# A change to a kernel

A Trainium2 kernel in raw Bass. Each change is traced through the code before it is run; then its result is given, and at the end why.

## The inputs

The reference program's inputs, by name, type and shape:

~~~text
L0_attn_hidden_states: float32 [8, 256, 256]
L0_attn_w_qkv: float32 [256, 768]
L0_attn_b_qkv: float32 [768]
L0_attn_w_proj: float32 [256, 256]
L0_attn_b_proj: float32 [256]
L0_ffn_router_w: float32 [256, 64]
L0_ffn_router_bias: float32 [64]
L0_ffn_wg: float32 [64, 256, 64]
L0_ffn_wu: float32 [64, 256, 64]
L0_ffn_wd: float32 [64, 64, 256]
L0_ffn_swg: float32 [2, 256, 256]
L0_ffn_swu: float32 [2, 256, 256]
L0_ffn_swd: float32 [2, 256, 256]
L1_attn_W_in: float32 [9248, 256]
L1_attn_conv_w: float32 [512, 1, 4]
L1_attn_conv_b: float32 [512]
L1_attn_A_log: float32 [32]
L1_attn_D_param: float32 [512]
L1_attn_dt_bias: float32 [32]
L1_attn_W_out: float32 [256, 512]
L1_ffn_W0: float32 [1024, 256]
L1_ffn_bias0: float32 [1024]
L1_ffn_W1: float32 [256, 1024]
L1_ffn_bias1: float32 [256]
~~~

## The kernel

This version passes the check below. Parts that the changes do not touch are left out, as marked.

~~~python
from contextlib import ExitStack
import concourse.bass as bass
from concourse import mybir
F32 = mybir.dt.float32
F32R = mybir.dt.float32r
BF16 = mybir.dt.bfloat16
F16 = mybir.dt.float16
ALU = mybir.AluOpType
ACT = mybir.ActivationFunctionType
AX = mybir.AxisListType
P = 128
D = 256
KD = D // P
B, S = 8, 256
NT = B * S // P
TOK = B * S
EPS = 1e-5
NH, HD = 16, 16
FE, TOPK = 64, 4
BIG = 3.0e38
SH, SHD, SN = 32, 16, 128
# ... lines 22 to 24 left out
NCH = TOK // CHUNK
TPC = CHUNK // P
# ... lines 27 to 30 left out
class Chip:
    def __init__(self, nc):
        self.nc, self.count = nc, 0
        self.bank, self.held, self.kept = 0, [[], []], 0
    def next_stage(self):
        self.bank = 1 - self.bank
# ... lines 37 to 51 left out
    def memory(self, ctx):
        def sb(name, shape, dt=F32):
            self.count += 1
            return ctx.enter_context(self.nc.sbuf_tensor(f"{name}_{self.count}", shape, dt))
        def pb(name, shape):
            self.count += 1
            return ctx.enter_context(self.nc.psum_tensor(f"{name}_{self.count}", shape, F32))
        return sb, pb
# ... lines 60 to 81 left out
VW = 2 * HD
FRONT = NT // NCH
FSEQS = FRONT // 2
def stage_front(chip, x, xh, xl, ident, vpad, qk_dram, stack, consts, ins):
    nc = chip.nc
    chip.next_stage()
    NB = 2 * KD
    STEPS = NCH * NB
    PARTBUFS = 3
    with ExitStack() as ctx:
        sb, pb = chip.memory(ctx)
# ... lines 93 to 106 left out
        turned = [pb(f"turned{n}", [P, KD, S]) for n in range(2)]
        pq = [pb(f"pq{n}", [P, CHUNK]) for n in range(3)]
        pv = [pb(f"pv{n}", [P, D]) for n in range(2)]
# ... lines 110 to 121 left out
        def tiles(g):
            return slice(g * FRONT, (g + 1) * FRONT)
# ... lines 124 to 127 left out
        with nc.Block() as block:
            @block.sync
            def _(sp):
# ... lines 131 to 140 left out
                for n in range(STEPS):
# ... lines 142 to 153 left out
                for m in range(STEPS - PARTBUFS, STEPS):
# ... lines 155 to 262 left out
            def _(dve):
# ... lines 264 to 295 left out
                def keep(t):
# ... lines 297 to 302 left out
                    for odd in range(2):
                        at = odd * (VW + HD)
                        last = nc.vector.tensor_tensor(pairs[:, :, at:at + HD], heads(pv[t % 2][:], odd),
# ... lines 306 to 327 left out
HALF = NH // 2
UNITS = 2 * B
# ... lines 330 to 335 left out
S_BANKS, T_BANKS = 3, 2
# ... lines 337 to 343 left out
NE = 64
RAWS = 1 + SHARED
FIRST_HIGH, FIRST_LOW = 2 - HALF, 14
EARLY_NORMS = 2
Y_STATS, Y_MEASURE, X_STATS, X_MEASURE = 5, 8, 10, 12
Y_SCALE, ROWS = 9, 13
def chunk_at(block, first):
    g, at = divmod(block - first, 4)
    return g if at == 0 and 0 <= g < EARLY_NORMS else None
def measure(nc, link, norms, kind, tiles):
    moments = norms["moments"]
    for i in tiles:
        last = nc.vector.bn_aggr(moments[:, kind, i, :], norms["stats"][:, kind, i, :])
    link(last)
    part = slice(tiles.start, tiles.stop)
    nc.vector.tensor_scalar(norms["negmean"][:, kind, part], moments[:, kind, part, 0], -1.0, None, ALU.mult)
    return nc.vector.tensor_scalar(norms["var"][:, kind, part], moments[:, kind, part, 1], EPS, None, ALU.add)
def spread(nc, link, norms, kind, tiles):
    part = slice(tiles.start, tiles.stop)
    rstd = norms["rstd"][:, kind, part]
    link(nc.gpsimd.tensor_tensor(rstd, norms["var"][:, kind, part], norms["power"][:], ALU.pow))
    return nc.gpsimd.tensor_tensor(norms["shift"][:, kind, part], norms["negmean"][:, kind, part], rstd, ALU.mult)
# ... lines 366 to 368 left out
def load_stack(sp, qk_dram, stack, in_loaded, u):
    seq, k = u // 2, u % 2
    for side in range(2):
        for run in RUNS:
            r, z, at = run[side]
            src = qk_dram[side, k, seq, at:at + z - r, :, :]
            sp.dma_start(stack[r * HD:z * HD, u % ROOM, side, :, :].rearrange("p j l -> p (j l)"),
                         src.rearrange("r (c j) l -> (r c) (j l)", c=HD)).then_inc(in_loaded[u % ROOM], 16)
def stage_attention(chip, x, vpad, qk_dram, stack, consts, router, y, rows, norms, ident, blank, fill, xs_clear, ins):
    nc = chip.nc
    chip.next_stage()
    STEPS = UNITS * HALF
    LOADS = 2 * len(RUNS)
    with ExitStack() as ctx:
        sb, pb = chip.memory(ctx)
# ... lines 384 to 393 left out
        ps = [pb(f"ps{n}", [P, 512]) for n in range(S_BANKS)]
        pst = [pb(f"pst{n}", [P, 512]) for n in range(T_BANKS)]
        po = [pb(f"po{n}", [P, 2, S]) for n in range(2)]
        misc = pb("misc", [P, 512])
# ... lines 398 to 410 left out
        def tiles(g):
            return range(g * TPC, (g + 1) * TPC)
# ... lines 413 to 420 left out
        with nc.Block() as block:
            @block.sync
            def _(sp):
# ... lines 424 to 427 left out
                def place(u):
                    sp.wait_ge(max_split, u + 1)
                    for part in range(PARTS):
                        row = stack[SHIFT + part:SHIFT + part + 1, u % ROOM, 0, :, :]
                        sp.dma_start(row.rearrange("p j (t l) -> p (j t) l", l=P),
                                     short[:, part, :]).then_inc(shift_loaded[u % 2], 16)
# ... lines 434 to 440 left out
                for name in ("bias", "sums", "places"):
# ... lines 442 to 453 left out
            def _(pool):
# ... lines 455 to 473 left out
                for u in range(UNITS + 2):
# ... lines 475 to 481 left out
                    if g is not None:
                        part = slice(g * TPC, (g + 1) * TPC)
                        pool.wait_ge(y_scaled, g + 1)
                        nc.gpsimd.tensor_tensor(flat(x[:, part, :]), flat(x[:, part, :]), flat(y[:, part, :]),
# ... lines 486 to 491 left out
            def _(pe):
                pe.wait_ge(loaded, 6 * 16)
                pe.wait_ge(ones_set, 2)
                def scores(n):
# ... lines 496 to 501 left out
                    dst = ps[n % S_BANKS]
                    nc.tensor.matmul(dst[:, 0:P], q[:, 0:P], k[:, 0:P], start=True, stop=True)
                    nc.tensor.matmul(dst[:, P:3 * P], q[:, P:S], k, start=True, stop=True,
                                     skip_group_check=True).then_inc(scored, 1)
                def scores_turned(n):
# ... lines 507 to 513 left out
                    nc.tensor.matmul(dst[:, 0:S], k[:, 0:P], q, start=True, stop=False, skip_group_check=True)
                    nc.tensor.matmul(dst[:, 0:P], identb[:], mask[:], start=False, stop=True,
                                     skip_group_check=True)
                    nc.tensor.matmul(dst[:, S:3 * P], k[:, P:S], q[:, P:S], start=True, stop=False,
                                     skip_group_check=True)
                    nc.tensor.matmul(dst[:, S:3 * P], identb[:], mask[:], start=False, stop=True,
                                     skip_group_check=True).then_inc(turned, 1)
                def values(u):
# ... lines 522 to 525 left out
                    for odd in range(2):
                        for m, (lo, col) in enumerate(((0, 0), (P, S))):
                            for side in range(2):
                                for g in range(QUADS):
                                    h = k * HALF + 2 * g + odd
                                    left_side = (vpad[:, 2 * seq + m, h * VW:(h + 1) * VW], ones[:, odd, :])[side]
                                    last = nc.tensor.matmul(
# ... lines 533 to 535 left out
                                        skip_group_check=True)
# ... lines 537 to 545 left out
                def project(seq):
# ... lines 547 to 550 left out
                    for t in range(2):
                        for k in range(KD):
                            last = nc.tensor.matmul(misc[:, t * D:(t + 1) * D], oT[:, seq % 2, k, t * P:(t + 1) * P],
                                                    wproj[:, k, :], start=(k == 0), stop=(k == KD - 1),
                                                    skip_group_check=True)
                    last.then_inc(projected, 1)
                for i in range(-LEAD * HALF, LAST_ADD):
                    n = i + LEAD * HALF
                    if n < STEPS:
                        scores(n)
                    if 0 <= i < STEPS:
# ... lines 562 to 571 left out
            def _(act):
# ... lines 573 to 587 left out
                for i in range(-LEAD * HALF, STEPS + 2 * HALF):
                    n = i + LEAD * HALF
                    if 0 <= i < STEPS:
# ... lines 591 to 607 left out
            def _(dve):
                def maxima(n):
# ... lines 610 to 614 left out
                    src, dst = ps[n % S_BANKS], masked[:, n % 2, :]
# ... lines 616 to 632 left out
                def add(seq):
                    dve.wait_ge(projected, seq + 1)
                    nc.vector.tensor_tensor(y[:, 2 * seq:2 * seq + 2, :], misc[:].rearrange("p (t n) -> p t n", n=D),
                                            bproj[:].unsqueeze(1).broadcast_to([P, 2, D]), ALU.add
# ... lines 637 to 642 left out
                def block_norms(at):
                    seq = (at - Y_STATS) // 2
                    if (at - Y_STATS) % 2 == 0 and 0 <= seq < 2 * EARLY_NORMS:
# ... lines 646 to 649 left out
                    g = chunk_at(at, Y_MEASURE)
                    if g is not None:
                        measure(nc, link, norms, OF_Y, tiles(g)).then_inc(y_measured, 1)
                    g = chunk_at(at, X_STATS)
                    if g is not None:
                        dve.wait_ge(x_added, g + 1)
                        for m in tiles(g):
                            last = nc.vector.bn_stats(norms["stats"][:, OF_X, m, :], x[:, m, :])
                        link(last)
                    g = chunk_at(at, X_MEASURE)
                    if g is not None:
                        measure(nc, link, norms, OF_X, tiles(g)).then_inc(x_measured, 1)
                dve.wait_ge(loaded, 6 * 16)
                for i in range(-LEAD * HALF, LAST_ADD + 1):
                    n = i + LEAD * HALF
                    if n < STEPS:
                        maxima(n)
                    u = i // HALF - 2
                    if i % HALF == AT_BLOCK and 0 <= u < UNITS:
                        for half in range(2):
                            invert(u, half)
                        normalise(u)
                        block_norms(u + 2)
                    if i % HALF == AT_BLOCK + 1 and FIRST_LOW <= i // HALF < FIRST_LOW + RAWS:
                        low(i // HALF - FIRST_LOW)
# ... lines 675 to 684 stand in the diff
SLOT_TILES = NE + OVER
SLOT_ROWS = SLOT_TILES * P
BLANK = 8
BLANKS = SLOT_TILES // BLANK
QUAD = 4
SWIRL = 1
NQ = SLOT_TILES // QUAD
COPIES = 3 * QUAD
DEEP = 3
AHEAD = 4
IN_FLIGHT = 2
WEXP = D + P
U32 = mybir.dt.uint32
I32 = mybir.dt.int32
def stage_moe(chip, begun, router, spare, x, rows, norms, xh, xl, y, ident, xs, ys, t, ins):
    with ExitStack() as same:
        ahead = {"weights": chip.memory(same)[0]("weights", [P, NE, WEXP])}
    ahead["xg"] = rows[:, 0:DEEP * QUAD, :].rearrange("p (n s) d -> p n s d", s=QUAD)
    ahead["rest"] = flat(rows[:, DEEP * QUAD:, :])
    ahead["x_loaded"] = [chip.kept_sem("x_loaded") for _ in range(DEEP)]
    ahead["w_loaded"] = [chip.kept_sem("w_ahead") for _ in range(AHEAD)]
    with ExitStack() as room:
        chip.memory(room)[0]("held", [P, AHEAD * QUAD, WEXP])
        stage_route(chip, x, rows, norms, xh, xl, y, ident, xs, t, ahead, router, ins)
    begun.close()
    with ExitStack() as room:
        chip.memory(room)[0]("taken", [P, NE, WEXP])
        stage_slots(chip, spare, ident, xs, ys, ahead, t, ins)
def quad_rows(dram, g):
    return dram[g * QUAD * P:(g + 1) * QUAD * P, :].rearrange("(p s) d -> p s d", s=QUAD)
def load_quad(sp, xs, ahead, g):
    sp.dma_start(ahead["xg"][:, g % DEEP, :, :], quad_rows(xs, g)).then_inc(ahead["x_loaded"][g % DEEP], 16)
def load_experts(sp, ahead, ins, q, done):
    sp.dma_start(ahead["weights"][:, q * QUAD:(q + 1) * QUAD, :], ins["expert_quads"][q, :, :, :]).then_inc(done, 16)
# ... lines 719 to 725 stand in the diff
    with ExitStack() as ctx:
        sb, pb = chip.memory(ctx)
        logit = sb("logit", [P, NT, NE])
        ranked = sb("ranked", [P, NT, NE + TOPK])
        best = sb("best", [P, NT, 8])
        left = sb("left", [P, NT, NE + TOPK])
        chosen = sb("chosen", [P, NT, NE], BF16)
        expd = sb("expd", [P, NT, NE])
        moved = sb("moved", [P, NT, NE])
        place = sb("place", [P, NT, NE])
        last4 = sb("last4", [P, NT, 8])
        top = sb("top", [P, NT])
        total = sb("total", [P, NT])
        inv = sb("inv", [P, NT])
        count_i = sb("count_i", [P, NE], I32)
        tiles_i = sb("tiles_i", [P, NE], I32)
        scan = sb("scan", [P, 2, 2 * NE])
        table = sb("table", [P, PARTIES + 1, 4, NE])
        row = sb("row", [P, 6, NE])
        until = sb("until", [P, PARTIES, NE])
        before = sb("before", [P, PARTIES, NE])
        own = sb("own", [P, 2])
        own_i = sb("own_i", [P, 2], I32)
        spot = sb("spot", [P, 3, NT, TOPK], U32)
        gate = sb("gate", [P, 2, CHUNK])
# ... lines 751 to 757 stand in the diff
        acc = [pb(f"acc{n}", [P, 2, D]) for n in range(2)]
        turned = [acc[0][:], acc[1][:], pg[0][:].rearrange("p (k l) -> p k l", l=S)]
        logits = [bank[:, 0:TPC * NE].rearrange("p (i e) -> p i e", e=NE) for bank in (pu, pg[1])]
        chain, pool_link = chip.sem("router_chain"), chip.sem("pool_link")
        var_ready, rstd_ready, y_scaled = chip.sem("var_ready"), chip.sem("rstd_ready"), chip.sem("y_scaled")
        xn_ready, xn_turned = chip.sem("xn_ready"), chip.sem("xn_turned")
        hi_ready, lo_ready, logits_out = chip.sem("hi_ready"), chip.sem("lo_ready"), chip.sem("logits_out")
        logits_done = chip.sem("logits_done")
        shifted, exp_done = chip.sem("shifted"), chip.sem("exp_done")
        chosen_done, ranks_done = chip.sem("chosen_done"), chip.sem("ranks_done")
        owner_found, owner_turned, owner_out = (chip.sem(n) for n in ("owner_found", "owner_turned", "owner_out"))
        slots_ready, scattered = chip.sem("slots_ready"), [chip.kept_sem("scattered") for _ in range(IN_FLIGHT)]
        gate_done, up_done, silu_done = chip.sem("gate_done"), chip.sem("up_done"), chip.sem("silu_done")
        prod_done, hi_done, lo_done = chip.sem("prod_done"), chip.sem("hi_done"), chip.sem("lo_done")
        down_done, y_out = chip.sem("down_done"), chip.sem("y_out")
        def tiles(g):
            return slice(g * TPC, (g + 1) * TPC)
        def normed(kind, g):
            return NORM_ORDER.index((kind, g)) + 1
        with nc.Block() as block:
# ... lines 778 to 786 left out
            def _(pool):
# ... lines 788 to 792 left out
                for g in range(EARLY_NORMS, NCH):
                    deviations(OF_Y, g)
                for g in range(NCH):
                    pool.wait_ge(slots_ready, g + 1)
                    for i in range(g * TPC, (g + 1) * TPC):
                        for k in range(TOPK):
                            n = i * TOPK + k
                            if n == BEFORE_ROWS:
                                for late in range(EARLY_NORMS, NCH):
# ... lines 802 to 808 left out
            def _(pe):
                def turn(g):
                    for b in (2 * g, 2 * g + 1):
                        if g >= EARLY_NORMS:
                            pe.wait_ge(xn_ready, b - 2 * EARLY_NORMS + 1)
                        if b >= len(turned):
                            pe.wait_ge(lo_ready, b - len(turned) + 1)
                        for n in range(2):
                            for k in range(KD):
                                last = nc.tensor.transpose(turned[b % len(turned)][:, k, n * P:(n + 1) * P],
                                                           rows[:, 2 * b + n, k * P:(k + 1) * P], ident[:])
                        last.then_inc(xn_turned, 1)
                parts = [(a, w, k) for k in range(KD) for a, w in ((xh, wh), (xh, wl), (xl, wh))]
                def score(g):
                    if g >= 2:
                        pe.wait_ge(logits_out, g - 1)
                    for i in range(TPC):
                        if i % 2 == 0:
                            pe.wait_ge(lo_ready, 2 * g + i // 2 + 1)
                        t0 = (g * TPC + i) * P
                        for m, (a, w, k) in enumerate(parts):
                            last = nc.tensor.matmul(logits[g % 2][:, i, :], a[:, k, t0:t0 + P], w[:, k, :],
# ... lines 831 to 853 stand in the diff
                    rank(g)
# ... lines 855 to 862 stand in the diff
                turn(3)
                score(3)
                place_chunk(2)
                place_chunk(3)
                pe.wait_ge(logits_out, NCH)
                def hidden(bank, s, col, c, done):
                    tok = bass.ts(c, CHUNK)
                    terms = [(w, a, k) for k in range(KD) for w, a in ((sh, xh), (sh, xl), (sl, xh))]
                    for m, (w, a, k) in enumerate(terms):
                        last = nc.tensor.matmul(bank[:], w[:, s, col + k * P:col + (k + 1) * P], a[:, k, tok],
                                                start=(m == 0), stop=(m == len(terms) - 1))
                    last.then_inc(done, 1)
                def down(c, s):
                    pe.wait_ge(lo_done, c * SHARED + (s + 1))
                    if s == 0:
                        after(pe, y_out, c)
                    for i in range(TPC):
                        for m, (a, w) in enumerate(((hh, sh), (hh, sl), (hl, sh))):
                            last = nc.tensor.matmul(acc[i // 2][:, i % 2, :], a[:, s % 2, i * P:(i + 1) * P],
                                                    w[:, s, 2 * D:3 * D], start=(s == 0 and m == 0 and i % 2 == 0),
                                                    stop=(s == SHARED - 1 and m == 2), skip_group_check=True)
# ... lines 884 to 898 left out
                nc.tensor.matmul(pn[0:1, 2 * P:3 * P], own[:, 0:1], ident[:], start=True, stop=True,
                                 skip_group_check=True).then_inc(owner_turned, 1)
                down(NOW - 1, SHARED - 1)
            @block.scalar
            def _(act):
# ... lines 904 to 920 left out
                    for b in (2 * g, 2 * g + 1):
                        high_part(b)
                high_parts(0)
                high_parts(1)
                scale_y(2)
                scale_y(3)
                fill_rows(2)
                high_parts(2)
                fill_rows(3)
                high_parts(3)
                def take(c):
                    act.wait_ge(down_done, (c + 1) * SHARED)
                    for n in range(2):
                        last = nc.scalar.activation(y[:, c * TPC + 2 * n:c * TPC + 2 * n + 2, :], acc[n][:], ACT.Copy)
                    last.then_inc(y_out, 1)
                for n in range(STEPS):
                    act.wait_ge(gate_done, n + 1)
                    if n >= 2:
                        act.wait_ge(prod_done, n - 1)
                    nc.scalar.activation(gate[:, n % 2, :], pg[n % 2][:], ACT.Silu).then_inc(silu_done, 1)
                    act.wait_ge(prod_done, n + 1)
# ... lines 942 to 948 stand in the diff
                        take(n // SHARED - 1)
                take(NOW - 1)
            @block.vector
            def _(dve):
                link = linker(dve, chain)
                def statistics(src, kind, g):
                    for i in range(g * TPC, (g + 1) * TPC):
                        last = nc.vector.bn_stats(norms["stats"][:, kind, i, :], src[:, i, :])
                    link(last)
                    measure(nc, link, norms, kind, range(g * TPC, (g + 1) * TPC)).then_inc(var_ready, 1)
                def add(g):
                    dve.wait_ge(y_scaled, g - EARLY_NORMS + 1)
                    link(nc.vector.tensor_tensor(flat(x[:, tiles(g), :]), flat(x[:, tiles(g), :]),
                                                 flat(y[:, tiles(g), :]), ALU.add))
                def low_parts(g):
                    for b in range(2 * g, 2 * g + 2):
                        dve.wait_ge(hi_ready, b + 1)
                        nc.vector.tensor_tensor(xl[:, :, b * S:(b + 1) * S], turned[b % len(turned)],
                                                xh[:, :, b * S:(b + 1) * S].bitcast(F32),
                                                ALU.subtract).then_inc(lo_ready, 1)
                def choose(g):
                    dve.wait_ge(logits_done, g + 1)
                    link(nc.vector.tensor_tensor(ranked[:, tiles(g), 0:NE], logits[g % 2],
                                                 bias[:].unsqueeze(1).broadcast_to([P, TPC, NE]), ALU.add))
                    nc.vector.tensor_copy(logit[:, tiles(g), :], logits[g % 2]).then_inc(logits_out, 1)
                    for i in range(g * TPC, (g + 1) * TPC):
                        last = nc.vector.max(best[:, i, :], ranked[:, i, :])
                    link(last)
                    for i in range(g * TPC, (g + 1) * TPC):
                        last = nc.vector.match_replace(left[:, i, :], best[:, i, :], ranked[:, i, :], -BIG)
                    link(last)
                    nc.vector.tensor_tensor(chosen[:, tiles(g), :], ranked[:, tiles(g), 0:NE], left[:, tiles(g), 0:NE],
                                            ALU.not_equal).then_inc(chosen_done, 1)
                def set_tables():
                    nc.vector.memset(table[:, 0, N_SEEN:N_LIMIT, :], 0.0)
                    nc.vector.memset(table[:, 0, N_LIMIT, :], float(P))
                    link(nc.vector.tensor_copy(table[:, 0, N_BASE, :], places[:, 0:NE]))
                def tables(n):
                    old, new = table[:, n, :, :], table[:, n + 1, :, :]
                    limit, here, more, ahead, gap, step_by = (row[:, m, :] for m in range(6))
                    dve.wait_ge(ranks_done, n + 1)
                    link(nc.vector.tensor_tensor(new[:, N_SEEN, :], old[:, N_SEEN, :], pn[:, n * NE:(n + 1) * NE],
                                                 ALU.add))
                    nc.vector.tensor_tensor(limit, old[:, N_LIMIT, :], old[:, N_SEEN, :], ALU.subtract)
                    nc.vector.tensor_tensor(here, old[:, N_BASE, :], old[:, N_SEEN, :], ALU.add)
                    link(nc.vector.tensor_scalar(count_i[:], new[:, N_SEEN, :], P - 1.0, None, ALU.add))
                    link(nc.vector.tensor_scalar(tiles_i[:], count_i[:], 7, None, ALU.logical_shift_right))
                    link(nc.vector.tensor_scalar(new[:, N_OVER, :], tiles_i[:], -1.0, 0.0, ALU.add, ALU.max))
                    nc.vector.tensor_scalar(new[:, N_LIMIT, :], new[:, N_OVER, :], float(P), float(P), ALU.mult, ALU.add)
                    nc.vector.tensor_tensor(more, new[:, N_OVER, :], old[:, N_OVER, :], ALU.subtract)
                    link(nc.vector.tensor_tensor(scan[:, 0, NE:], new[:, N_OVER, :], old[:, N_OVER, :], ALU.subtract))
                    for m in range(6):
                        a, b = scan[:, m % 2, :], scan[:, (m + 1) % 2, :]
                        link(nc.vector.tensor_tensor(b[:, NE:], a[:, NE:], a[:, NE - 2 ** m:2 * NE - 2 ** m], ALU.add))
                    start = 0.0 if n == 0 else until[:, n - 1, NE - 1:NE]
                    link(nc.vector.tensor_scalar(until[:, n, :], scan[:, 0, NE:], start, None, ALU.add))
                    link(nc.vector.tensor_tensor(ahead, until[:, n, :], new[:, N_OVER, :], ALU.subtract))
                    link(nc.vector.tensor_scalar(ahead, ahead, float(P), float((NE - 1) * P), ALU.mult, ALU.add))
                    link(nc.vector.tensor_tensor(gap, ahead, old[:, N_BASE, :], ALU.subtract))
                    if n + 1 < PARTIES:
# ... lines 1009 to 1017 stand in the diff
                    link(nc.vector.tensor_tensor(moved[:, part, :], ranks, every(limit), ALU.is_ge))
                    link(nc.vector.tensor_tensor(moved[:, part, :], moved[:, part, :], every(gap), ALU.mult))
                    link(nc.vector.scalar_tensor_tensor(moved[:, part, :], ranks, 1.0, moved[:, part, :],
                                                        ALU.add, ALU.add))
                    link(nc.vector.tensor_tensor(moved[:, part, :], moved[:, part, :], every(here), ALU.add))
                    link(nc.vector.tensor_tensor(place[:, part, :], moved[:, part, :], chosen[:, part, :], ALU.mult))
                    for i in range(g * TPC, (g + 1) * TPC):
                        last = nc.vector.max(last4[:, i, :], place[:, i, :])
                    link(last)
                    spots = [spot[:, n, part, :] for n in range(3)]
                    link(nc.vector.tensor_scalar(slots[:, part, :], last4[:, part, 0:TOPK], -1.0, None, ALU.add))
                    link(nc.vector.tensor_scalar(spots[1], slots[:, part, :], 7, SWIRL, ALU.logical_shift_right,
                                                 ALU.logical_shift_left))
                    link(nc.vector.tensor_tensor(spots[0], slots[:, part, :], spots[1], ALU.add))
                    link(nc.vector.tensor_scalar(spots[0], spots[0], P - 1, 2, ALU.bitwise_and,
                                                 ALU.logical_shift_left))
                    nc.vector.tensor_scalar(spots[1], slots[:, part, :], 7, QUAD - 1, ALU.logical_shift_right,
                                            ALU.bitwise_and)
                    link(nc.vector.tensor_scalar(spots[2], slots[:, part, :], 9, 9, ALU.logical_shift_right,
                                                 ALU.logical_shift_left))
                    link(nc.vector.tensor_tensor(spots[0], spots[0], spots[1], ALU.bitwise_or))
                    nc.vector.tensor_tensor(slots[:, part, :], spots[0], spots[2], ALU.bitwise_or
# ... lines 1040 to 1043 left out
                    link(nc.vector.tensor_scalar(own_i[:, 0:1], own[:, 1:2], 0.0, None, ALU.add))
                    link(nc.vector.tensor_scalar(own_i[:, 1:2], own_i[:, 0:1], NE - 1, None, ALU.bitwise_and))
                    nc.vector.tensor_copy(own[:, 0:1], own_i[:, 1:2]).then_inc(owner_found, 1)
                def step(n):
                    dve.wait_ge(silu_done, n + 1)
                    dve.wait_ge(up_done, n + 1)
                    if n >= 2:
                        dve.wait_ge(lo_done, n - 1)
                        dve.wait_ge(hi_done, n - 1)
                    nc.vector.tensor_tensor(prod[:, n % 2, :], gate[:, n % 2, :], pu[:], ALU.mult).then_inc(prod_done, 1)
                    dve.wait_ge(hi_done, n + 1)
                    if n >= 2:
                        dve.wait_ge(down_done, n - 1)
                    nc.vector.tensor_tensor(hl[:, n % 2, :], prod[:, n % 2, :], hh[:, n % 2, :].bitcast(F32),
                                            ALU.subtract).then_inc(lo_done, 1)
                statistics(y, OF_Y, 2)
                nc.vector.memset(ranked[:, :, NE:], BIG)
                link(nc.vector.memset(scan[:], 0.0))
                set_tables()
                low_parts(0)
                low_parts(1)
# ... lines 1065 to 1099 stand in the diff
                        link(nc.vector.tensor_tensor(moved[:], moved[:], expd[:], ALU.mult))
                        link(nc.vector.tensor_reduce(share[:, :, k], moved[:], AX.X, ALU.add))
                dve.wait_ge(owner_turned, 1)
                nc.vector.tensor_copy(owner[:], pn[0:1, 2 * P:3 * P]).then_inc(owner_out, 1)
def stage_slots(chip, spare, ident, xs, ys, ahead, t, ins):
    nc = chip.nc
    chip.next_stage()
    owner = t["owner"]
    with ExitStack() as ctx:
        sb, pb = chip.memory(ctx)
        xg, weights = ahead["xg"], ahead["weights"]
        xT = sb("xT", [P, 2, QUAD, D])
        gate = sb("gate", [P, 2, QUAD * P])
        hT = ahead["rest"].rearrange("p (n c) -> p n c", n=2)
        copies = sb("copies", [P, COPIES, WEXP])
        yg = [spare[:, n, 0:QUAD * D].rearrange("p (s d) -> p s d", d=D) for n in range(2)]
        pt = [pb(f"pt{n}", [P, 2, D]) for n in range(2)]
        pgu = [pb(f"pgu{n}", [P, QUAD * P]) for n in range(2)]
        py = [[pb(f"py{n}{k}", [P, QUAD, P]) for k in range(KD)] for n in range(2)]
        w_loaded = ahead["w_loaded"] + [chip.sem("w_loaded") for _ in range(AHEAD, NE // QUAD)]
        x_loaded = ahead["x_loaded"]
# ... lines 1121 to 1261 left out
def stage_mid(chip, x, y, xh, xl, ys, moe, t, ident, ins):
# ... lines 1263 to 1267 left out
    with ExitStack() as ctx:
        sb, pb = chip.memory(ctx)
# ... lines 1270 to 1290 left out
        turned = [pb(f"turned{n}", [P, KD, S]) for n in range(2)]
        pin = [pb(f"pin{n}", [P, CHUNK]) for n in range(3)]
        pv = [pb(f"pv{n}", [P, CHUNK]) for n in range(2)]
        pt = pb("pt", [P, NT, SH])
# ... lines 1295 to 1321 left out
        def tiles(g):
            return slice(g * TPC, (g + 1) * TPC)
# ... lines 1324 to 1329 left out
        with nc.Block() as block:
# ... lines 1331 to 1393 left out
            def _(pe):
# ... lines 1395 to 1440 left out
                def late_down(n):
# ... lines 1442 to 1445 left out
                    for i in range(TPC):
                        for m, (a, w) in enumerate(((hh, sh), (hh, sl), (hl, sh))):
                            last = nc.tensor.matmul(acc[i // 2][:, i % 2, :], a[:, i * P:(i + 1) * P],
                                                    w[:, s, 2 * D:3 * D], start=(s == 0 and m == 0 and i % 2 == 0),
                                                    stop=(s == SHARED - 1 and m == 2), skip_group_check=True)
# ... lines 1451 to 1605 left out
            def _(dve):
# ... lines 1607 to 1701 left out
                nc.vector.scalar_tensor_tensor(ld_tok[:], soft[:], -1.0,
                                               rate[:].unsqueeze(1).broadcast_to([P, NT, SH]), ALU.mult, ALU.mult
# ... lines 1704 to 1710 left out
def stage_ssm(chip, x, xh, xl, y, ys, moe, ident, ins):
    with ExitStack() as outer:
# ... lines 1713 to 1729 left out
        with ExitStack() as joint:
            sb, pb = chip.memory(joint)
# ... lines 1732 to 1734 left out
            shared = {
# ... lines 1736 to 1738 left out
                "banks": [pb(f"joint{n}", [P, CHUNK]) for n in range(JOINT)],
# ... lines 1740 to 1747 left out
PER = 2 * GROUPS
# ... lines 1749 to 1751 left out
BPC = CHUNK // S
# ... lines 1753 to 1764 left out
def stage_ssm_heads(chip, x, xh, xl, y, t, shared, ins):
# ... lines 1766 to 1772 left out
    with ExitStack() as ctx:
        sb, pb = chip.memory(ctx)
# ... lines 1775 to 1793 left out
        pcb = [pb(f"pcb{n}", [P, CHUNK]) for n in range(2)]
        py = [pb(f"py{n}", [P, CHUNK]) for n in range(2)]
        pstate = pb("pstate", [P, B * SHD])
# ... lines 1797 to 1814 left out
        def sums(head):
# ... lines 1816 to 1821 left out
        with nc.Block() as block:
            @block.sync
            def _(sp):
# ... lines 1825 to 1842 left out
                for n in range(HEAD_STEPS):
# ... lines 1844 to 1848 left out
                    sp.dma_start(cumrow[:, n % CUMS, :], row.broadcast_to([P, CHUNK])
# ... lines 1850 to 1863 left out
                for half in range(2):
                    part = slice(half * PER // 2, (half + 1) * PER // 2)
                    sp.dma_start(shared["ffn_raw"][:, part, :], ins["ffn_w"][:, part, :]
                                 ).then_inc(shared["raw_loaded"][half], 16)
            @block.gpsimd
            def _(pool):
# ... lines 1870 to 1875 left out
                def split(b, j):
# ... lines 1877 to 1880 left out
                    nc.gpsimd.tensor_tensor(wh[:, j, :], wraw[:, i % 2, :], none[:].broadcast_to([P, WCOL]),
# ... lines 1882 to 1885 left out
                def values(b, j):
                    h = ORDER[j]
                    at = h % 2 * SHD
                    nc.gpsimd.tensor_copy(padded[:, j, :, at:at + SHD], val[:, b, :, h * SHD:(h + 1) * SHD]
# ... lines 1890 to 1911 left out
            def _(pe):
# ... lines 1913 to 1919 left out
                def states(i):
# ... lines 1921 to 1927 left out
                    for k in range(KD):
                        last = nc.tensor.matmul(pstate[:], wraw[:, i % 2, k * P:(k + 1) * P],
                                                sums(b * PER + ORDER[j])[:, k * P:(k + 1) * P],
# ... lines 1931 to 1950 left out
                def outputs(n):
# ... lines 1952 to 1960 left out
                    for i in range(TPC):
                        for g in range(GROUPS):
                            last = nc.tensor.matmul(
# ... lines 1964 to 1966 left out
                                start=(not odd and i == 0), stop=(odd == 1), skip_group_check=True)
                    for q in range(BPC):
                        at = (c * BPC + q) * 2 * SHD
                        for g in range(GROUPS):
                            head = b * PER + ORDER[odd * GROUPS + g]
                            last = nc.tensor.matmul(
                                bank[g * 32:(g + 1) * 32, q * S + P:(q + 1) * S],
                                sums(head)[:, at:at + 2 * SHD], cS[:, (n - GROUPS + 1 + g) % KEEP, q, :],
                                start=False, stop=(odd == 1), skip_group_check=True)
# ... lines 1976 to 2005 left out
            def _(act):
# ... lines 2007 to 2022 left out
                for q in range(B):
                    n = q * KD
                    act.wait_ge(summed, n + 1)
                    at = slice(q * SHD, (q + 1) * SHD)
                    src = psum[n % len(psum)][:].rearrange("p (h d) -> p h d", d=SHD)
                    nc.scalar.activation(early[:, :, at], src[:, 0:EARLY, :], ACT.Copy)
                    nc.scalar.activation(late[:, :, at], src[:, EARLY:SH, :], ACT.Copy).then_inc(sums_out[0], 1)
# ... lines 2030 to 2036 left out
            def _(dve):
                def decayed_values(q):
# ... lines 2039 to 2043 left out
                    nc.vector.tensor_tensor(dst, src, by.unsqueeze(3).broadcast_to([P, NC, PER, SHD]),
                                            ALU.mult).then_inc(decayed, 1)
                def keep_sums(q):
                    n = q * KD + 1
                    dve.wait_ge(summed, n + 1)
                    at = slice(P + q * SHD, P + (q + 1) * SHD)
                    src = psum[n % len(psum)][:].rearrange("p (h d) -> p h d", d=SHD)
                    nc.vector.tensor_copy(early[:, :, at], src[:, 0:EARLY, :])
                    nc.vector.tensor_copy(late[:, :, at], src[:, EARLY:SH, :]).then_inc(sums_out[1], 1)
                def keep_states(i):
# ... lines 2054 to 2056 left out
                    nc.vector.tensor_tensor(
                        sums(head).rearrange("p (q z d) -> p q z d", z=2, d=SHD),
                        pstate[:].rearrange("p (q d) -> p q d", d=SHD).unsqueeze(2).broadcast_to([P, B, 2, SHD]),
                        pick[:, head % 2, :].rearrange("p (z d) -> p z d", d=SHD).unsqueeze(1)
                        .broadcast_to([P, B, 2, SHD]), ALU.mult).then_inc(state_out, 1)
                def mask_row(n):
# ... lines 2063 to 2065 left out
                    nc.vector.tensor_tensor(masked[:, n % 2, :].rearrange("p (i l) -> p i l", l=P),
                                            cumrow[:, n % CUMS, :].rearrange("p (i l) -> p i l", l=P),
                                            mask[:].unsqueeze(1).broadcast_to([P, TPC, P]), ALU.add
# ... lines 2069 to 2122 left out
def stage_back(chip, t, x, y, xh, ident, shared, ins):
# ... lines 2124 to 2129 left out
    with ExitStack() as ctx:
        sb, pb = chip.memory(ctx)
# ... lines 2132 to 2146 left out
        turned = [pb(f"turned{n}", [P, KD, S]) for n in range(2)]
        ph = [pb(f"ph{n}", [P, CHUNK]) for n in range(2)]
        banks = shared["banks"]
        acc = [banks[JOINT - 1][:].rearrange("p (i d) -> p i d", d=D), pb("acc1", [P, 2, D])[:]]
# ... lines 2151 to 2167 left out
        def tiles(g):
            return slice(g * TPC, (g + 1) * TPC)
        def bank_of(b):
            return banks[b] if b < JOINT else banks[(b - JOINT) % (JOINT - 1)]
        with nc.Block() as block:
# ... lines 2173 to 2191 left out
            def _(pe):
# ... lines 2193 to 2219 left out
                def down(g, n):
# ... lines 2221 to 2226 left out
                    for i in range(TPC):
                        for j, w in enumerate((wh, wl)):
                            last = nc.tensor.matmul(acc[i // 2][:, i % 2, :], hid[:, m % DEEP_HID, i * P:(i + 1) * P],
                                                    w[:, n, D:2 * D], start=(n == 0 and j == 0 and i % 2 == 0),
                                                    stop=(n == NFH - 1 and j == 1), skip_group_check=True)
# ... lines 2232 to 2305 left out
            def _(dve):
# ... lines 2307 to 2335 left out
                def leave(g):
                    dve.wait_ge(down_done, (g + 1) * NFH)
                    for i in range(TPC // 2):
                        last = nc.vector.tensor_tensor(y16[:, 2 * i:2 * i + 2, :], acc[i][:],
                                                       bias1[:].unsqueeze(1).broadcast_to([P, 2, D]), ALU.add)
# ... lines 2341 to 2368 left out
def program(nc, io):
    with ExitStack() as mem:
# ... lines 2371 to 2383 left out
        def fill(sp, blank, part):
            rows = xs.rearrange("(a p n) d -> a p (n d)", p=P, n=BLANK)
            sp.dma_start(rows[part, :, :], flat(blank[:])).then_inc(xs_clear, 16)
        with ExitStack() as att:
# ... lines 2388 to 2410 left out
            router = {name: begun.enter_context(nc.sbuf_tensor("router_" + name, shape, dt, side="right"))
                      for name, shape, dt in (("sl", [P, SHARED, WBLK], F32R), ("wl", [P, KD, NE], F32R),
                                              ("sh", [P, SHARED, WBLK], F32R), ("wh", [P, KD, NE], F32R),
                                              ("bias", [P, NE], F32), ("sums", [P, 2, P], BF16),
# ... lines 2415 to 2439 left out
def layouts(a):
    import numpy as np
    def bcast(v):
        return np.broadcast_to(v.reshape(1, -1), (P, v.size)).copy()
# ... lines 2444 to 2456 left out
    for part in range(PARTS):
        alibi[part, 0] = left.astype(alibi.dtype)[:, None]
        left = left - left.astype(alibi.dtype).astype(np.float32)
        alibi[part, 1] = np.arange(S)
# ... lines 2461 to 2479 left out
    sums = np.ones((P, 2, P), np.float32)
    sums[:, 0] = ~low & ~np.eye(P, dtype=bool)
    out["router_sums"] = sums.astype(np.dtype("bfloat16"))
# ... lines 2483 to 2523 left out
~~~

## The check

Each version is built for the chip and then run in the instruction-level simulator with its race detector on. The run must end, and the outputs must be finite and agree with the reference within bounds. A version can fail by a data race, a semaphore race, a deadlock, NaN or inf, wrong values, a read of memory that it has not written, or a refusal by the build. The simulator fills memory that was never written with NaN and refuses most reads of bytes that still belong to an earlier tile.

## Change 1, to the kernel above

~~~diff
--- before.py
+++ after.py
@@ -675,10 +675,10 @@
                     if i % HALF == AT_ADD and u >= 2 and u % 2 == 0:
                         add(u // 2 - 1)
 OVER = NE
-PARTIES = 2
+PARTIES = NCH
 N_SEEN, N_OVER, N_LIMIT, N_BASE = range(4)
 NORM_ORDER = [(OF_Y, 2), (OF_Y, 3), (OF_X, 2), (OF_X, 3)]
-BEFORE_ROWS = 6
+BEFORE_ROWS = 5
 LATE = 2
 NOW = NCH - LATE
 LATE_STEPS = SHARED * LATE
@@ -719,7 +719,7 @@
 def stage_route(chip, x, rows, norms, xh, xl, y, ident, xs, t, ahead, router, ins):
     nc = chip.nc
     chip.next_stage()
-    TB = 8
+    TB = TPC
     STEPS = SHARED * NOW
     slots, share, owner = t["slots"], t["share"], t["owner"]
     wh, wl, bias, sums, places, sh, sl = (router[n] for n in ("wh", "wl", "bias", "sums", "places", "sh", "sl"))
@@ -751,7 +751,8 @@
         prod = sb("prod", [P, 2, CHUNK])
         hh = sb("hh", [P, 2, CHUNK], F32R)
         hl = sb("hl", [P, 2, CHUNK], F32R)
-        ps = [pb(f"ranks{n}", [P, TB, NE]) for n in range(2)]
+        ranks = [pb(f"ranks{n}", [P, 2 * TB, NE]) for n in range(2)]
+        ps = [ranks[n % 2][:, n // 2 * TB:(n // 2 + 1) * TB, :] for n in range(NCH)]
         pn = pb("counts", [P, CHUNK])
         pg = [pb(f"pg{n}", [P, CHUNK]) for n in range(2)]
         pu = pb("pu", [P, CHUNK])
@@ -831,23 +832,18 @@
                                                     start=(m == 0), stop=(m == len(parts) - 1))
                     last.then_inc(logits_done, 1)
                 def count(g):
-                    n = g * TPC // TB
                     for j in range(g * TPC, (g + 1) * TPC):
-                        nc.tensor.matmul(pn[:, n * NE:(n + 1) * NE], sums[:, 1, :], chosen[:, j, :],
-                                         start=(j == n * TB), stop=(j == (n + 1) * TB - 1), skip_group_check=True)
+                        nc.tensor.matmul(pn[:, g * NE:(g + 1) * NE], sums[:, 1, :], chosen[:, j, :],
+                                         start=(j == g * TB), stop=(j == (g + 1) * TB - 1), skip_group_check=True)
                 def rank(g):
-                    n = g * TPC // TB
-                    at = g * TPC % TB
-                    last = nc.tensor.matmul(ps[n][:, at:at + TPC, :], sums[:, 0, :], chosen[:, tiles(g), :],
-                                            start=(at == 0), stop=False, skip_group_check=True)
-                    for j in range(g * TPC, (g + 1) * TPC):
-                        to = j + 1 - n * TB
-                        if to < TB:
-                            last = nc.tensor.matmul(ps[n][:, to:, :], sums[:, 1, :],
-                                                    chosen[:, j:j + 1, :].broadcast_to([P, TB - to, NE]),
-                                                    start=False, stop=(to == TB - 1), skip_group_check=True)
-                    if at:
-                        last.then_inc(ranks_done, 1)
+                    nc.tensor.matmul(ps[g], sums[:, 0, :], chosen[:, tiles(g), :], start=True, stop=False,
+                                     skip_group_check=True)
+                    for to in range(1, TB):
+                        j = g * TB + to - 1
+                        last = nc.tensor.matmul(ps[g][:, to:, :], sums[:, 1, :],
+                                                chosen[:, j:j + 1, :].broadcast_to([P, TB - to, NE]),
+                                                start=False, stop=(to == TB - 1), skip_group_check=True)
+                    last.then_inc(ranks_done, 1)
                 def place_chunk(g):
                     pe.wait_ge(chosen_done, g + 1)
                     count(g)
@@ -855,8 +851,8 @@
                 turn(0)
                 turn(1)
                 score(0)
+                place_chunk(0)
                 score(1)
-                place_chunk(0)
                 place_chunk(1)
                 turn(2)
                 score(2)
@@ -942,7 +938,7 @@
                     if n >= 2:
                         act.wait_ge(down_done, n - 1)
                     nc.scalar.activation(hh[:, n % 2, :], prod[:, n % 2, :], ACT.Copy).then_inc(hi_done, 1)
-                    if n == 1:
+                    if n == 2:
                         act.wait_ge(shifted, 1)
                         nc.scalar.activation(flat(expd[:]), flat(logit[:]), ACT.Exp).then_inc(exp_done, 1)
                     if n % SHARED == 0 and n:
@@ -1009,9 +1005,7 @@
                         link(nc.vector.scalar_tensor_tensor(step_by, more, 0.0, gap, ALU.is_gt, ALU.mult))
                         link(nc.vector.tensor_tensor(new[:, N_BASE, :], old[:, N_BASE, :], step_by, ALU.add))
                 def find_slots(g):
-                    n = g * TPC // TB
-                    at = g * TPC % TB
-                    ranks, part = ps[n][:, at:at + TPC, :], tiles(g)
+                    ranks, part = ps[g], tiles(g)
                     def every(row):
                         return row.unsqueeze(1).broadcast_to([P, TPC, NE])
                     limit, here, gap = row[:, 0, :], row[:, 1, :], row[:, 4, :]
@@ -1065,35 +1059,38 @@
                 statistics(y, OF_Y, 3)
                 choose(0)
                 add(2)
-                choose(1)
                 tables(0)
                 find_slots(0)
                 statistics(x, OF_X, 2)
                 add(3)
                 statistics(x, OF_X, 3)
+                choose(1)
+                tables(1)
                 find_slots(1)
                 low_parts(2)
                 choose(2)
                 low_parts(3)
                 choose(3)
-                tables(1)
+                tables(2)
                 find_slots(2)
                 step(0)
+                tables(3)
+                step(1)
                 find_slots(3)
-                step(1)
+                step(2)
                 find_owners()
                 link(nc.vector.tensor_reduce(top[:], logit[:], AX.X, ALU.max))
                 nc.vector.tensor_tensor(logit[:], logit[:], top[:].unsqueeze(2).broadcast_to([P, NT, NE]),
                                         ALU.subtract).then_inc(shifted, 1)
-                step(2)
+                step(3)
                 dve.wait_ge(exp_done, 1)
                 link(nc.vector.tensor_tensor(flat(expd[:]), flat(expd[:]), flat(chosen[:]), ALU.mult))
                 link(nc.vector.tensor_reduce(total[:], expd[:], AX.X, ALU.add))
                 link(nc.vector.reciprocal(inv[:], total[:]))
                 link(nc.vector.tensor_tensor(expd[:], expd[:], inv[:].unsqueeze(2).broadcast_to([P, NT, NE]), ALU.mult))
-                for n in range(3, STEPS):
+                for n in range(4, STEPS):
                     step(n)
-                    k = n - 3
+                    k = n - 4
                     if k < TOPK:
                         link(nc.vector.tensor_tensor(moved[:], place[:],
                                                      last4[:, :, k:k + 1].broadcast_to([P, NT, NE]), ALU.is_equal))
~~~

### Trace

1. Hunks in order.
 - Constants: `PARTIES = NCH` (2 to 4) sizes `table`, `until` and `before`. `BEFORE_ROWS` goes 6 to 5, a Pool scatter index.
 - `TB = TPC` (8 to 4).
 - PSUM: `ranks` holds two banks, and `ps` is four half-bank views.
 - PE `count`/`rank`: one group per chunk in `pn` and `ps[g]`, with `ranks_done` raised once per chunk.
 - PE order: `place_chunk(0)` moves before `score(1)`.
 - ACT: Exp at n == 2.
 - DVE `find_slots`: `ranks = ps[g]`.
 - DVE order: `choose(1)` is later, there are four `tables`, steps shift by one, and `k = n - 4`.

2. Sizes. The arrays `logit[NT, NE]` and `logits` of TPC*NE columns, with `NT = B*S//P` = 16 and PARTIES going 2 to NCH, fit NCH = 4 and TPC = 4: `turn(3)` takes b = 6, 7, which are the last 4 of 16 tiles in all. `table` grows by 2*4*64*4 = 2048 B, and `until` and `before` by 512 B each, 3 KiB in total. The SBUF total cannot be formed from the printed lines. PSUM before: ranks 2, pn 1, pg 2, pu 1, acc 2 = 8 banks. After: `[P, 2 * TB, NE]` is 8*64*4 = 2 KiB, so it is still 8 banks.

3. `BEFORE_ROWS = 5`. Can Pool block DVE? At n = 5 of chunk 0, Pool runs the X deviations, which need the statistics of x. DVE issues `statistics(x, OF_X, 2)`, `add(3)` and `statistics(x, OF_X, 3)` after `find_slots(0)`. `add(3)` waits `y_scaled`, whose Y deviations Pool issues before its scatter loop. No cycle appears; the bodies on Pool are partly left out.

4. `ps` views: ps[0] = ranks0 tiles 0..3, ps[1] = ranks1 0..3, ps[2] = ranks0 4..7, ps[3] = ranks1 4..7. Does `start=True` of `rank(2)` hurt ps[0]? The Trainium skill's PSUM page says the first matmul clears the written bits of the whole bank but not the data, and ps[0]'s group is already complete. Accumulation in rank: the start matmul covers all 256 columns, then to = 1, 2, 3 add tile j = 4g + to - 1 onto tiles to..3. These are the right prefix sums, and `last` is bound before `then_inc`.

5. Bank sharing in `ranks`. `rank(2)` writes ranks0 after `chosen_done` 3, which `choose(2)` raises behind `find_slots(0)` on DVE, whose reads of ps[0] are followed by `link`. `rank(3)` writes ranks1 after `chosen_done` 4, behind `find_slots(1)`. `find_slots(2)` reads ranks0 while `rank(3)` may write ranks1: different banks. These accesses stay apart.

6. Bank sharing in `pn`: all four count groups lie in one 2 KiB bank, columns 0:64, 64:128, 128:192, 192:256. Reader: `tables(n)`, `dve.wait_ge(ranks_done, n + 1)`, then an add with `pn[:, n * NE:(n + 1) * NE]`.
 - count(1) needs `chosen_done` 2, from `choose(1)`, which DVE issues after `tables(0)`. The read in `tables(0)` was linked, so it is ordered.
 - count(2) needs `chosen_done` 3, from `choose(2)`, after `tables(1)`. Ordered.
 - count(3) needs `chosen_done` 4, from `choose(3)`. DVE order is now `choose(3)`, `tables(2)`, so the increment comes before the read. Does anything else hold count(3) until `tables(2)` has read?

7. PE side: `turn(3)`, `score(3)`, `place_chunk(2)`, `place_chunk(3)`. `place_chunk` is `pe.wait_ge(chosen_done, g + 1)`, `count(g)`, `rank(g)`. After rank(2) raises `ranks_done` to 3, PE has only the wait for `chosen_done` >= 4. `choose(3)` needs `logits_done` 4 from `score(3)`, so PE normally finishes count(2) and rank(2) while `choose(3)` works through its max and match_replace. Then one increment to 4 releases both sides: PE starts four matmuls into `pn[:, 192:256]`, and DVE, with `ranks_done` already 3, starts the read of `pn[:, 128:192]`. No wait in either direction lies between them. `pe.wait_ge(logits_out, NCH)` stands after `place_chunk(3)` and cannot help; `logits_out` 4 is also raised before `tables(2)`.

8. Do disjoint columns save it? The PSUM page states that a TensorE write and a VectorE access of one bank and quadrant at once raise a collision, disjoint columns included, and that the rule is to guard by bank and quadrant. Both touch all 128 partitions of the `counts` bank. In the former order, each pn reader had its chunk pair complete: `tables(0)` preceded `choose(2)`, and `tables(1)` came after the last count. The new third party is what opens the overlap.

9. `tables(3)`: it waits `ranks_done` 4, after count(3), and the next pn write is the transpose at columns 256:384 behind `owner_found`, issued later on DVE. No overlap there.

10. Table arithmetic for four parties: an expert's new tiles start at until - more, so base is (NE - 1 + until - over)*P plus the running index; this is what `ahead` computes. `step_by` moves `N_BASE` only when `more` > 0. `until[:, n - 1, NE - 1:NE]` carries the total, and `new` at n = 3 is index 4 of 5. Each `find_slots(g)` stands between `tables(g)` and `tables(g+1)`, so `row` holds the right limit, here and gap. Values come out right; `find_owners` is partly left out.

11. Deadlock. PE: place_chunk(0) waits choose(0), which needs only score(0). choose(1) needs score(1), behind place_chunk(0). turn(2) needs place_chunk(1), hence choose(1), and low_parts(2) comes later on DVE. `tables(3)` after `step(0)`: PE issued rank(3) before any `hidden`. ACT at n = 2 raises `hi_done` 3 before waiting `shifted`; DVE passes step(2) with it, raises `shifted`, then step(3) waits `silu_done` 4, which follows Exp. No cycle.

12. `k = n - 4` needs STEPS >= 8. STEPS = 2*SHARED, and the old `n - 3` needed 7, so an even STEPS of at least 8 already held. All four shares are computed.

13. Ranking: the only fault found is step 7, count(3) against the read in `tables(2)` on the `counts` bank. It is unordered on every schedule, and close in time because one increment releases both. The remaining doubt is whether the detector judges by bank or only by overlapping bytes; the check does name bank conflicts. The forecast is a data race on that PSUM bank.

Verdict before the run: it fails with a data race (chance of passing: 29 in 100).

### Result

The version failed with a data race.

~~~text
PsumBankConflict: PSUM bank conflict (core 0): PE WRITE(counts_148) and the earlier DVE READ(counts_148) both use PSUM bank 2, partitions 0-31, and nothing orders them: the earlier instruction is DVE instruction #909 and engine PE is only synchronized with DVE instructions through #908.
Prior Instruction I-5117 : DVE TensorTensor wait:S[ranks_done_168]>=3 out=[dt.float32@table_135_set+768:[[1280, 128], [1, 64]]] in=[dt.float32@table_135_set+512:[[1280, 128], [1, 64]], dt.float32@counts_148_set+128:[[512, 128], [1, 64]]] op=AluOpType.add  update:S[router_chain_154]++1
Current Instruction I-4519 :  PE Matmult wait:S[chosen_done_167]>=4 out=[dt.float32@counts_148_set+192:[[512, 128], [1, 64]]] in=[dt.bfloat16@chosen_124_set+768:[[1024, 128], [1, 64]], dt.bfloat16@router_sums_set+128:[[256, 128], [1, 128]]] start_tensor_calc=True stop_tensor_calc=False tile_size=(128, 128) tile_position=(0, 0) 
~~~

## Trying a fix

Step 7 found this: I-5117 is the read of `counts` from column 128 in `tables(2)`, I-4519 the first matmul of `count(3)` at 192, admitted by `chosen_done` 4. That increment must follow the read, so `tables(2)` has to precede `choose(3)`.

~~~diff
--- before.py
+++ after.py
@@ -1071,6 +1071,6 @@
                 choose(2)
                 low_parts(3)
+                tables(2)
                 choose(3)
-                tables(2)
                 find_slots(2)
                 step(0)
~~~

The linked read in `tables(2)` now precedes the increment that releases `count(3)`. No cycle shows: `ranks_done` 3 needs `place_chunk(2)`, behind `score(3)`, which needs `low_parts(3)`, still earlier on DVE; `choose(3)` needs only `score(3)`. `choose(3)` leaves `row` alone, so `find_slots(2)` keeps its values. No memory is added. The remaining risk is a hidden fault in the left-out scatter, `find_owners` or step lines, or in the four-party values. Chance of passing: 83 in 100.

The patched version passed the check.

The run confirms that the race on `counts` is gone and that no second fault shows under the check (the patched version was not run on a chip). The patch is a cure: the increment now follows the linked read. It gives up an overlap, since `choose(3)` can no longer run on DVE while PE still works through `count(2)` and `rank(2)`. The other three `tables` calls need no mend. The words "must" and "has to" in the try are too strong: holding PE's `count(3)` on a semaphore that the read itself raises would order the pair as well. The body of `linker` is left out, so that `link` waits for the read is taken from its use; the passing run agrees with it.

## Why change 1 failed

The deciding rule, from the Trainium skill's PSUM page, is that order is owed per bank and quadrant, even for disjoint columns. The former order kept it: `tables(0)` ran before `choose(2)`, and `tables(1)` waited for an increment raised after the last count. By that page an overlap on a chip raises `PSUM_COLLISION`, and the read mostly returns wrong data.

The trace in hindsight. Step 7 decided it by naming the exact pair, and step 8 supplied the bank rule. Two asides prove false. Step 13 says that the check names bank conflicts, but the printed check lists a data race and other failures and does not name a bank conflict. Steps 7 and 13 say that one increment releases both sides, but the increment to 4 releases only PE: the message shows `ranks_done` >= 3 as the only semaphore wait of the read, which otherwise just follows `choose(3)` in DVE's own order.

The result settles step 13's doubt: the detector judges by bank and partitions, since the two column ranges are disjoint. The pass of the patched version supports steps 3, 10, 11 and 12 in the simulator, the place of `tables(2)` being the only difference; step 11's deadlock trace had to be made again for that place, as the forecast did. Steps 3 and 10 leaned partly on left-out lines, in the Pool bodies and `find_owners`. Step 2 left the SBUF total open, and the build accepted it.

To carry over. When a change regroups or reorders accesses to a PSUM bank that several engines use, check for each read that every access of another engine to the same bank and quadrant is either complete before the read starts or held until the read has ended, even when the columns are disjoint.
